# A change to a kernel

A Trainium2 kernel in raw Bass. Each change is traced through the code before it is run; then its result is given, and at the end why.

## The inputs

The reference program's inputs, by name, type and shape:

~~~text
L0_attn_x: float32 [16, 512, 256]
L0_attn_Wq: float32 [256, 256]
L0_attn_bq: float32 [256]
L0_attn_Wk: float32 [256, 256]
L0_attn_bk: float32 [256]
L0_attn_Wv: float32 [256, 256]
L0_attn_bv: float32 [256]
L0_attn_Wo: float32 [256, 256]
L0_ffn_router_w: float32 [8, 256]
L0_ffn_router_b: float32 [8]
L0_ffn_temperature: float32 [1]
L0_ffn_wg: float32 [8, 256, 512]
L0_ffn_wp: float32 [8, 256, 512]
L0_ffn_wo: float32 [8, 512, 256]
~~~

## The kernel

This version passes the check below. Parts that the changes do not touch are left out, as marked.

~~~python
from contextlib import ExitStack
import concourse.bass as bass
from concourse import mybir
ALU = mybir.AluOpType
ACT = mybir.ActivationFunctionType
AX_X = mybir.AxisListType.X
F32 = mybir.dt.float32
U32 = mybir.dt.uint32
BF16 = mybir.dt.bfloat16
P = 128
NEG = -1.0e9
LN_EPS = 1e-5
Q_PART = (0, 0, 1, 0, 2, 1)
# ... lines 14 to 65 stand in the diff
        return sum(jobs_in(i, bank) for i in range(b)) + jobs_before(b, name, arg) + 1
    ahead = jobs_in(0, bank) + jobs_in(1, bank) - 2 * jobs_in(2, bank)
    return b * jobs_in(2, bank) + (ahead + jobs_before(2, name, arg) + 1)
def build(nc, x, Wq, bq, Wk, bk, Wv, bv, Wo, router_w, router_b, temperature, wg, wp, wo, out, dbg=None):
    B, N, E = x.shape
    H, D = 16, E // 16
    NE, _, FF = wg.shape
    KT = E // P
    TT = N // P
    GROUPS, GH = 4, 4
    STEP = GH * TT
    UNITS = GROUPS * STEP
# ... lines 78 to 82 left out
    BATCH_TILES = B * TT
    SCALE = float(D) ** -0.5
    J = BATCH_TILES
    TOP = 2
    REGION = B * N + P
    MIN_TILES = TOP * B * N // P
    NT = (TOP * B * N + NE * (P - 1)) // P
# ... lines 90 to 95 stand in the diff
    with ExitStack() as ctx:
        def sb(name, shape, dt):
# ... lines 98 to 100 left out
        def sem(name):
            return ctx.enter_context(nc.semaphore(name))
# ... lines 103 to 106 left out
        stacks = sb("stacks", [P, 2, H, N], BF16)
# ... lines 108 to 112 left out
        xc = sb("xc", [P, KT, N], F32)
# ... lines 114 to 118 left out
        attc = sb("attc", [P, KT, N], F32)
        xres = sb("xres", [P, TT, E], F32)
        srow = sb("srow", [P, TOP, TT, ROW], F32)
        xn = srow[:, 0, :, 0:E]
# ... lines 123 to 137 left out
        wvT = sb("wvT", [P, KT, E], F32)
        woT = sb("woT", [P, KT, E], F32)
# ... lines 140 to 190 left out
        slots_d = nc.dram_tensor("slots_scratch", (NE * REGION + (NT - MIN_TILES + 1) * P, ROW), F32, kind="Internal").ap()
# ... lines 192 to 207 left out
        ln_done = [sem("ln1_done"), sem("ln2_done")]
# ... lines 209 to 213 left out
        job_full = [sem("job_full0"), sem("job_full1")]
        job_read = [sem("job_read0"), sem("job_read1")]
# ... lines 216 to 222 left out
        base_set = sem("base_set")
        base_stored = sem("base_stored")
# ... lines 225 to 227 left out
        part_max_set, col_max_set = sem("part_max_set"), sem("col_max_set")
# ... lines 229 to 236 left out
        table_set = sem("table_set")
        pads_set = sem("pads_set")
# ... lines 239 to 245 stand in the diff
        tinT_full, tinT_read = sem("tinT_full"), sem("tinT_read")
        g_full, g_read = sem("g_full"), sem("g_read")
# ... lines 248 to 255 left out
        def is_reg(v):
            return not isinstance(v, int)
        def wait(eng, s, v):
            if is_reg(v) or v > 0:
                eng.wait_ge(s, v)
        def wait_apart(eng, s, v):
            wait(eng, s, v)
            if is_reg(v):
                eng.sem_inc(passed, 1)
        def here(b, who):
            return True if is_reg(b) else present(b, who)
        def over_batches(eng, body):
            for b in range(3):
                body(b)
            with eng.Fori(3, B - 1) as b:
# ... lines 271 to 280 stand in the diff
        def _(pe):
            def mm(o, l, r, start=True, stop=True):
                return nc.tensor.matmul(o, l, r, start=start, stop=stop)
            pe.wait_ge(ident_set, 3)
            pe.wait_ge(w_loaded, 16 * 4)
            for m in range(4):
                for e in range(KT):
# ... lines 288 to 295 left out
            pe.wait_ge(w_copied, 7)
            for e in range(KT):
# ... lines 298 to 307 stand in the diff
                    rows16 = o[0:3 * GH, :].bitcast(BF16)
                    for t in range(TT):
                        last = nc.tensor.transpose(rows16[:, t * P:(t + 1) * P],
                                                   mxparts[:, arg % 2, t, :, :].rearrange("p i h -> p (i h)"), identb[:, :])
                elif name in ("q_proj", "k_proj"):
# ... lines 313 to 328 stand in the diff
                        last = nc.tensor.transpose(o[:, t * P:(t + 1) * P], xin[:, t, arg * P:(arg + 1) * P], ident[:, :])
                elif name == "out_rows":
                    bb = b if arg == 0 else b - 1
                    pe.wait_ge(o_read, bb * GROUPS + arg + 1)
# ... lines 333 to 361 stand in the diff
                        last = mm(o[:, 0:NE], ones[:, :], ex[:, t, :], t == 0, t == TT - 1)
                elif name == "ranks":
                    pe.wait_ge(sel_set, b - 1)
# ... lines 365 to 371 stand in the diff
                if s == 0:
                    pe.wait_ge(stack_placed[g], (b + 1) * 16 * 2 * PAIRS)
                    if not is_reg(b) and b == 0:
                        pe.wait_ge(edges_placed, 16 * 7)
                wait(pe, s1_read, n - 1)
                mm(s1[:, s % 2, :], qst[0:MAX_ROW, h, t * P:(t + 1) * P], kst[0:MAX_ROW, h, :]).then_inc(s1_full, 1)
            def score_keys(b, g, u):
                n = b * UNITS + g * STEP + u
# ... lines 380 to 382 left out
                wait(pe, exp_done, n - {0: 1, 1: 4, 2: 4}.get(u, 3) + 1)
                mm(s2[:, u % 3, :], kst[0:SROWS, h, t * P:(t + 1) * P], qst[0:SROWS, h, :]).then_inc(s2_full, 1)
            def weigh_values(b, g, t):
                pe.wait_ge(exp_done, b * UNITS + g * STEP + GH * (t + 1))
                if t == 0:
                    wait(pe, o_read, b * GROUPS + g)
                    name = ("v_proj", g // 2)
                    vb = b
                    wait(pe, job_read[bank_of(*name)], filled(vb, *name))
# ... lines 392 to 395 left out
            def body(b):
                for step in range(GROUPS):
                    g2 = (step + 2) % GROUPS
                    b2 = b if step >= 2 else b - 1
                    g3 = (step + 1) % GROUPS
                    b3 = b if step >= 3 else b - 1
                    do2 = here(b, "cur" if step >= 2 else "prev")
                    do3 = here(b, "cur" if step >= 3 else "prev")
                    for s in range(STEP):
                        if here(b, "cur"):
                            score_max(b, step, s)
                        if do2:
                            score_keys(b2, g2, s)
                        if s == 2 and do3:
# ... lines 410 to 417 stand in the diff
                for t in range(TT):
                    last = nc.tensor.transpose(s1[:, e, t * P:(t + 1) * P], xin[:, t, e * P:(e + 1) * P], ident[:, :])
                last.then_inc(w_turned, 1)
            for qk in range(2):
                w = (wqT, wkT)[qk]
                pe.wait_ge(w_copied, 11)
                for e in range(KT):
                    last = mm(misc[:, qk, :], w[:, e, 0:P], xc[:, e, :], e == 0, e == KT - 1)
# ... lines 426 to 429 left out
            def turn_in(i):
                pe.wait_ge(tin_loaded, 16 * (i + 1))
                wait(pe, tinT_read, i)
# ... lines 433 to 435 left out
            def up(i, w, o, expert, full, read):
                pe.wait_ge(tinT_read, i + 1)
                wait(pe, read, i)
# ... lines 439 to 442 left out
            def turn_hidden(i):
                pe.wait_ge(h_set, i + 1)
                wait(pe, hT_read, i)
# ... lines 446 to 448 left out
            def down(i, expert):
                pe.wait_ge(hT_read, i + 1)
                wait(pe, y_read, i)
# ... lines 452 to 481 left out
        def _(act):
# ... lines 483 to 499 left out
            copy(rwT[:, :, :], s1[:, 0, 0:KT * NE].rearrange("p (k n) -> p k n", k=KT)).then_inc(w_copied, 1)
# ... lines 501 to 503 left out
            for e in range(KT):
                act.wait_ge(w_turned, 10 + e)
                copy(xc[:, e, :], s1[:, e, :]).then_inc(w_copied, 1)
# ... lines 507 to 509 left out
            for qk in range(2):
                act.wait_ge(w_turned, 12 + qk)
                project_out(qk, 0, misc[:, qk, :], qk32[:, qk, 0, :])
                project_out(qk, 0, misc[:, qk, :], parts[:, 0, qk, 0, :]).then_inc(w_copied, 1)
            def job(b, name, arg):
                bank = bank_of(name, arg)
                src = misc[:, bank, :]
                wait_job(act, b, name, arg)
                if name == "max_rows":
                    bb = b if same_batch(arg) else b - 1
                    pg, pb = (arg - 1) % GROUPS, (bb if arg else bb - 1)
                    wait(act, max_placed[pg], (pb + 1) * 16 * 3)
                    last = copy(mrows[:, :], src[0:3 * GH, :].bitcast(BF16)[:, 0:N])
                elif name in ("q_proj", "k_proj"):
                    qk = 0 if name == "q_proj" else 1
                    n = b if arg else b + 1
                    wait(act, parts_set[arg], 2 * n)
                    project_out(qk, arg, src, qk32[:, qk, arg, :])
                    for g in (2 * arg, 2 * arg + 1):
                        wait(act, stack_placed[g], n * 16 * 2 * PAIRS)
# ... lines 530 to 546 stand in the diff
                last.then_inc(job_read[bank], 1)
            def exps(b, g, u):
                n = b * UNITS + g * STEP + u
                t = u // GH
                act.wait_ge(s2_full, n + 1)
                if u % GH == 0:
                    wait(act, pv_part, (b * GROUPS + g) * TT + t - 1)
                nc.scalar.activation(prob[:, t % 2, u % GH, :], s2[:, u % 3, :], ACT.Exp).then_inc(exp_done, 1)
            def outputs(b, g):
# ... lines 556 to 559 left out
                it = pb + 1 if pg else pb
                if is_reg(n) or n > 0:
# ... lines 562 to 579 stand in the diff
                for step in range(GROUPS):
                    g2 = (step + 2) % GROUPS
                    b2 = b if step >= 2 else b - 1
                    g3 = (step + 1) % GROUPS
                    b3 = b if step >= 3 else b - 1
                    for s in range(STEP):
                        if here(b, "cur" if step >= 2 else "prev"):
                            exps(b2, g2, s)
                        if s == 3 and here(b, "cur" if step >= 3 else "prev"):
# ... lines 589 to 595 stand in the diff
                if not last:
                    act.wait_ge(g_full, i + 1)
                    wait(act, h_set, i)
                    nc.scalar.activation(gsb[:, :], s1[:, 0, :], ACT.Relu).then_inc(g_read, 1)
                if not first:
                    act.wait_ge(hT_full, i)
                    wait(act, y_full, i - 1)
# ... lines 603 to 609 left out
        def _(dve):
# ... lines 611 to 617 left out
            def ln_statistics(which, src, b, tiles):
                if 0 in tiles:
                    wait(dve, ln_done[which], b * TT)
                for t in tiles:
                    nc.vector.bn_stats(stats[:, which, t, :], src[:, t, :]).then_inc(ln_stats[which], 1)
            def ln_means(which, b):
                for t in range(TT):
                    wait_apart(dve, ln_stats[which], b * TT + t + 1)
                    nc.vector.bn_aggr(mv[:, which, t, :], stats[:, which, t, :]).then_inc(ln_mean[which], 1)
            def ln_apply(which, dst, src, b, tiles):
                dve.wait_ge(ln_rstd[which], b + 1)
                for t in tiles:
                    nc.vector.tensor_scalar(dst[:, t, :], src[:, t, :], mv[:, which, t, 0:1], rstd[:, which, t:t + 1],
                                            ALU.subtract, ALU.mult).then_inc(ln_done[which], 1)
            def job(b, name, arg):
                bank = bank_of(name, arg)
                src = misc[:, bank, :]
                wait_job(dve, b, name, arg)
                if name == "v_proj":
                    wait(dve, pv_part, ((b - 1) * GROUPS + 2 * arg + 2) * TT)
                    last = nc.vector.tensor_tensor(
# ... lines 639 to 641 left out
                        .broadcast_to([P, TT, 8, D]), ALU.add)
                elif name == "out_rows":
                    bb = b if arg == 0 else b - 1
                    rows = src.rearrange("p (t h d) -> p t h d", t=TT, h=GH)
                    pa, it = (arg - 1) % GROUPS, (b - 1 if arg == 1 else b)
                    if is_reg(b) or b > 1 or (arg, b) not in ((0, 0),):
                        wait(dve, job_read[bank_of("out_rows", pa)], filled(it, "out_rows", pa))
# ... lines 649 to 657 stand in the diff
                        rden[:, :, :].unsqueeze(3).broadcast_to([P, TT, GH, D]), ALU.mult)
                elif name == "att_out":
                    if arg == 0:
                        dve.wait_ge(xres_loaded, 16 * b)
                    last = nc.vector.tensor_tensor(xres[:, 2 * arg:2 * arg + 2, :],
                                                   src.rearrange("p (t e) -> p t e", t=2),
                                                   xres[:, 2 * arg:2 * arg + 2, :], ALU.add)
                elif name == "router":
                    last = tt(sc[:, :, :], src[:, 0:TT * NE].rearrange("p (t n) -> p t n", t=TT), per_expert(rbb[:, :]),
                              ALU.add)
                elif name == "ranks":
                    tt(slotf[:, :, :], src[:, 0:TT * NE].rearrange("p (t n) -> p t n", t=TT),
                       per_expert(next_slot[:, :]), ALU.add).then_inc(slotf_set, 1)
                    dve.wait_ge(slotf_set, b - 1)
                    last = tt(next_slot[:, :], next_slot[:, :], src[:, TT * NE:(TT + 1) * NE], ALU.add)
                last.then_inc(job_read[bank], 1)
            routed = [0]
            ROUTE_LINKS = 29
            def route(n, at):
                def link(ins):
# ... lines 678 to 741 stand in the diff
                    link(red(posf[:, :, :], sel[:, :, :, :], AX_X, ALU.add))
                    nc.vector.tensor_copy(sidx[:, :, :], posf[:, :, :]).then_inc(srow_set, 1)
                    assert routed[0] == ROUTE_LINKS
            def maxima(b, g, s):
                n = b * UNITS + g * STEP + s
                if s == 0:
                    wait(dve, mparts_set, b * GROUPS + g - 1)
# ... lines 749 to 751 left out
            def body(b):
                for step in range(GROUPS):
                    for s in range(STEP):
                        if here(b, "cur"):
                            maxima(b, step, s)
                        at = (step, s)
                        if here(b, "next"):
# ... lines 759 to 762 left out
                            if at == (0, 9):
                                ln_means(0, b + 1)
# ... lines 765 to 785 stand in the diff
            ln_statistics(0, xin, 0, range(TT))
            ln_means(0, 0)
            ln_apply(0, xin, xin, 0, range(TT))
# ... lines 789 to 799 left out
            wait(dve, job_read[bank_of("ranks", 0)], filled(B + 1, "ranks", 0))
# ... lines 801 to 821 left out
            def turn_out(i):
                dve.wait_ge(tinT_full, i + 1)
                nc.vector.tensor_copy(meta[:, 0, :], tin[:, E:E + 2]).then_inc(meta_taken, 1)
                nc.vector.tensor_copy(tinT[:, :, :], s2[:, 2, 0:KT * P].rearrange("p (k n) -> p k n", k=KT))\
                    .then_inc(tinT_read, 1)
            def tile(i, first=False, last=False):
                if not last:
                    dve.wait_ge(p_full, i + 1)
                    dve.wait_ge(g_read, i + 1)
                    wait(dve, hT_full, i)
# ... lines 832 to 834 left out
                if not first:
                    dve.wait_ge(y_full, i)
                    wait(dve, y_added, 16 * (i - 1))
                    nc.vector.tensor_copy(yidx[:, :], meta[:, 2, 0:1]).then_inc(y_read_meta, 1)
                    ts(ysb[:, :], s2[:, 1, 0:E], meta[:, 2, 1:2], None, ALU.mult).then_inc(y_read, 1)
# ... lines 840 to 858 left out
        def _(pool):
# ... lines 860 to 867 left out
            nc.gpsimd.memset(edge[:, K_LAST, N - 1:N], 1.0).then_inc(edge_set, 1)
# ... lines 869 to 871 left out
            nc.gpsimd.memset(edge[:, Q_LAST, N - 1:N], NEG).then_inc(edge_set, 1)
            def rsqrt(which, b):
                wait_apart(pool, ln_mean[which], TT * (b + 1))
                nc.gpsimd.tensor_scalar(varp[:, which, :], mv[:, which, :, 1], LN_EPS, None, ALU.add)\
                    .then_inc(ln_varp[which], 1)
                wait_apart(pool, ln_varp[which], b + 1)
                nc.gpsimd.tensor_tensor(rstd[:, which, :], varp[:, which, :], nhalf[:, :], ALU.pow)\
                    .then_inc(ln_rstd[which], 1)
# ... lines 880 to 885 left out
            def split_qk(b, m, qk):
                n = 4 * b + 2 * m + qk
                if is_reg(n) or n > 0:
                    if qk == 1:
                        wait_apart(pool, parts_set[m], 2 * b + 1)
                    elif m == 1:
                        wait_apart(pool, parts_set[0], 2 * b + 2)
                    else:
                        wait_apart(pool, parts_set[1], 2 * b)
                hi, mid, lo = (parts[:, m, qk, i, :] for i in range(3))
                split_rest(qk32[:, qk, m, :], hi, mid, lo, rest[:, :], split_step, parts_set[m], n)
            def split_max(b, g):
                n = GROUPS * b + g
                value = mx[:, g % 2, :, :]
                hi, mid, lo = (mxparts[:, g % 2, :, i, :] for i in range(3))
                if is_reg(n) or n > 1:
                    pg, it = {0: (2, b - 1), 1: (3, b), 2: (0, b), 3: (1, b)}[g]
                    wait_apart(pool, job_full[bank_of("max_rows", pg)], filled(it, "max_rows", pg))
                wait_apart(pool, mparts_set, n)
                wait_apart(pool, s1_read, b * UNITS + STEP * (g + 1))
                nc.gpsimd.tensor_copy(hi, value).then_inc(mhigh_set, 1)
                wait_apart(pool, mhigh_set, n + 1)
                split_rest(value, hi, mid, lo, mxleft[:, :, :], msplit_step, mparts_set, n)
            pool.wait_ge(const_set, 2)
            rsqrt(0, 0)
            for qk in range(2):
                pool.wait_ge(w_copied, 12 + qk)
                split_qk(0, 0, qk)
            def scatter(n, c):
                if c == 0:
# ... lines 916 to 950 stand in the diff
            nc.gpsimd.affine_select(out=lower[:, :], in_=ones[:, :], compare_op=ALU.is_gt, fill=0.0, base=0,
                                    pattern=[[1, P]], channel_multiplier=-1).then_inc(route_const, 1)
            nc.gpsimd.memset(chosen[:, :, :], 0.0).then_inc(route_const, 1)
            for o, pattern, base, mult in (
                    (srow[:, 0, :, E], [[P, TT]], -N, 1), (srow[:, 1, :, E], [[P, TT]], -N, 1),
# ... lines 956 to 958 left out
                    (padrow[:, E:E + 1], [[1, 1]], B * N, 1)):
# ... lines 960 to 967 left out
            def add(i):
# ... lines 969 to 971 left out
                nc.gpsimd.indirect_dma_start(out, bass.IndirectOffsetOnAxis(ap=yidx[:, :], axis=0), ysb[:, :], None,
                                             compute_op=ALU.add).then_inc(y_added, 16)
            pool.wait_ge(base_stored, 16 * (B + 1))
# ... lines 975 to 979 left out
        def _(sp):
            def rows(t, b):
                return t[bass.ds(b * N, N), :].rearrange("(t p) e -> p t e", p=P)
# ... lines 983 to 985 left out
            sp.dma_start(xin[:, :, :], rows(x_flat, 0)).then_inc(x_loaded, 16)
# ... lines 987 to 993 left out
            with nc.allow_non_contiguous_dma("rows for all partitions"):
                sp.dma_start(bvb[:, :], bv.unsqueeze(0).broadcast_to([P, E])).then_inc(small_loaded, 16)
# ... lines 996 to 1003 left out
            def place_stack(b, g):
                m, half = g // 2, g % 2
                wait_apart(sp, parts_set[m], 2 * (b + 1))
                wait_apart(sp, s2_full, (b - 1) * UNITS + (g + 1) * STEP)
                for qk, (dst, pick) in enumerate(((qst, Q_PART), (kst, K_PART))):
                    for c in range(PAIRS):
                        sp.dma_start(dst[c * D:(c + 1) * D, GH * g:GH * (g + 1), :],
                                     parts[64 * half:64 * half + 64, m, qk, pick[c], :]).then_inc(stack_placed[g], 16)
            def place_max(b, g):
                it = b + 1 if g == 3 else b
                wait_apart(sp, job_read[bank_of("max_rows", g)], filled(it, "max_rows", g))
                for i in range(3):
                    sp.dma_start(qst[MAX_ROW + i:MAX_ROW + i + 1, GH * g:GH * (g + 1), :],
                                 mrows[GH * i:GH * (i + 1), :]).then_inc(max_placed[g], 16)
            def body(b):
                if here(b, "next"):
                    if is_reg(b) or b > 0:
                        wait_apart(sp, job_full[bank_of("x_cols", 1)], filled(b - 1, "x_cols", 1))
                    else:
                        sp.wait_ge(w_turned, 11)
                    sp.dma_start(xin[:, :, :], rows(x_flat, b + 1)).then_inc(x_loaded, 16)
                if here(b, "cur"):
# ... lines 1026 to 1047 stand in the diff
            sp.wait_ge(iota_set, IOTAS)
            for i in range(8):
                sp.dma_start(slots_d[NE * REGION + i * P:NE * REGION + (i + 1) * P, :], padrow[:, :]).then_inc(beyond_placed, 16)
            sp.dma_start(out[B * N:B * N + P, :], padrow[:, 0:E]).then_inc(base_stored, 16)
# ... lines 1052 to 1058 stand in the diff
            def load_tile(i):
                if is_reg(i) or i > 0:
                    wait_apart(sp, tinT_full, i)
                    wait_apart(sp, meta_taken, i)
                slot = sp.value_load(tabu[0:1, 0, bass.ds(i, 1)], min_val=0, max_val=slots_d.shape[0] - P)
                sp.dma_start(tin[:, :], slots_d[bass.ds(slot, P), :]).then_inc(tin_loaded, 16)
# ... lines 1065 to 1067 left out
            sp.wait_ge(base_stored, 16 * (B + 1))
# ... lines 1069 to 1088 left out
~~~

## The check

Each version is built for the chip and then run in the instruction-level simulator with its race detector on. The run must end, and the outputs must be finite and agree with the reference within bounds. A version can fail by a data race, a semaphore race, a deadlock, NaN or inf, wrong values, a read of memory that it has not written, or a refusal by the build. The simulator fills memory that was never written with NaN and refuses most reads of bytes that still belong to an earlier tile.

## Change 1, to the kernel above

~~~diff
--- before.py
+++ after.py
@@ -14,52 +14,50 @@
 K_PART = (0, 1, 0, 2, 0, 1)
 PAIRS = len(Q_PART)
 MISC = [
-    (0, 3, "max_rows", 3, "act", "prev"),
-    (0, 4, "q_proj", 1, "act", "cur"),
-    (0, 6, "k_proj", 1, "act", "cur"),
-    (0, 8, "col_sums", 0, "act", "routed"),
-    (0, 9, "out_rows", 1, "dve", "prev"),
-    (1, 2, "col_sums", 1, "act", "routed"),
-    (1, 3, "max_rows", 0, "act", "cur"),
-    (1, 5, "v_proj", 0, "dve", "cur"),
-    (1, 9, "out_rows", 2, "dve", "prev"),
-    (1, 12, "col_sums", 2, "act", "routed"),
-    (2, 3, "max_rows", 1, "act", "cur"),
-    (2, 4, "v_proj", 1, "dve", "cur"),
-    (2, 5, "x_cols", 0, "act", "next"),
-    (2, 6, "ranks", 0, "dve", "routed"),
-    (2, 7, "x_cols", 1, "act", "next"),
-    (2, 9, "out_rows", 3, "dve", "prev"),
-    (2, 10, "q_proj", 0, "act", "next"),
-    (2, 11, "k_proj", 0, "act", "next"),
-    (2, 12, "att_cols", 0, "act", "prev"),
-    (2, 13, "att_cols", 1, "act", "prev"),
-    (3, 0, "att_out", 0, "dve", "prev"),
-    (3, 1, "att_out", 1, "dve", "prev"),
-    (3, 3, "max_rows", 2, "act", "cur"),
-    (3, 9, "out_rows", 0, "dve", "cur"),
-    (3, 11, "xn_cols", 0, "act", "prev"),
-    (3, 12, "xn_cols", 1, "act", "prev"),
-    (3, 14, "router", 0, "dve", "prev"),
+    ("q_proj", 1, 0, "act", "cur", (0, 1, 3, 4)),
+    ("xn_cols", 0, 1, "act", "routed", (5,)),
+    ("xn_cols", 1, 0, "act", "routed", (7,)),
+    ("max_rows", 3, 1, "act", "prev", (7,)),
+    ("router", 0, 1, "dve", "routed", (9,)),
+    ("k_proj", 1, 0, "act", "cur", (9, 11, 12, 13)),
+    ("out_rows", 1, 1, "dve", "prev", (11,)),
+    ("v_proj", 0, 0, "dve", "cur", (15, 17, 19, 21)),
+    ("col_sums", 0, 1, "act", "routed", (21,)),
+    ("max_rows", 0, 1, "act", "cur", (23,)),
+    ("out_rows", 2, 1, "dve", "prev", (25,)),
+    ("v_proj", 1, 0, "dve", "cur", (29, 31, 33, 35)),
+    ("col_sums", 1, 1, "act", "routed", (32,)),
+    ("max_rows", 1, 1, "act", "cur", (35,)),
+    ("x_cols", 0, 1, "act", "next", (37,)),
+    ("x_cols", 1, 0, "act", "next", (38,)),
+    ("out_rows", 3, 1, "dve", "prev", (39,)),
+    ("q_proj", 0, 0, "act", "next", (41, 43, 44, 45)),
+    ("col_sums", 2, 1, "act", "routed", (43,)),
+    ("att_cols", 0, 1, "act", "prev", (45,)),
+    ("att_cols", 1, 1, "act", "prev", (47,)),
+    ("k_proj", 0, 0, "act", "next", (47, 48, 49, 51)),
+    ("att_out", 0, 1, "dve", "prev", (52, 53, 55, 56)),
+    ("ranks", 0, 0, "dve", "routed", (54,)),
+    ("att_out", 1, 0, "dve", "prev", (57, 59, 60, 61)),
+    ("out_rows", 0, 1, "dve", "cur", (58,)),
+    ("max_rows", 2, 1, "act", "cur", (60,)),
 ]
 def same_batch(arg):
     return arg < 3
 def present(b, who):
     return {"cur": b < 16, "prev": 0 < b < 17, "next": b < 15, "routed": b > 1}[who]
 def bank_of(name, arg):
-    return [(n, a) for _, _, n, a, _, _ in MISC].index((name, arg)) % 2
+    return next(bank for n, a, bank, _, _, _ in MISC if (n, a) == (name, arg))
 def jobs_before(b, name, arg):
     n = 0
-    for i, (_, _, other, a, _, who) in enumerate(MISC):
-        if who == "next" and (other, a) == (name, arg) and not present(b, who):
-            raise ValueError("no such job")
+    for other, a, bank, _, who, _ in MISC:
         if (other, a) == (name, arg):
             return n
-        if i % 2 == bank_of(name, arg) and present(b, who):
+        if bank == bank_of(name, arg) and present(b, who):
             n += 1
     raise ValueError(name)
 def jobs_in(b, bank):
-    return sum(1 for i, j in enumerate(MISC) if i % 2 == bank and present(b, j[5]))
+    return sum(1 for _, _, bk, _, who, _ in MISC if bk == bank and present(b, who))
 def filled(b, name, arg):
     bank = bank_of(name, arg)
     if isinstance(b, int):
@@ -90,6 +88,8 @@
     ROW = E + 2
     ITERS = 3
     IOTAS = 9
+    ROUTE_START = 12
+    PERIOD = 11
     FT = FF // P
     assert out.shape[0] == B * N + P
     assert (B, TT, KT, H) == (16, 4, 2, 16)
@@ -239,7 +239,7 @@
         pad_placed = sem("pad_placed")
         beyond_placed = sem("beyond_placed")
         srow_set = sem("srow_set")
-        srow_placed = sem("srow_placed")
+        srow_placed = [sem("srow_placed0"), sem("srow_placed1")]
         up_loaded = sem("up_loaded")
         down_loaded = sem("down_loaded")
         tin_loaded = sem("tin_loaded")
@@ -271,10 +271,12 @@
                 body(b)
             for b in range(B - 1, B + 2):
                 body(b)
-        def jobs(b, step, slot, engine=None, late=0):
-            at = STEP * step + slot - late
-            return [(n, a) for st, sl, n, a, e, who in MISC
-                    if STEP * st + sl == at and engine in (None, e) and here(b, who)]
+        def emptied(b, at, engine):
+            return [(n, a) for n, a, _, e, who, places in MISC
+                    if places[-1] + 1 == at and e == engine and here(b, who)]
+        def wait_other(eng, sems, b, name, arg, bank):
+            if bank_of(name, arg) != bank:
+                wait(eng, sems[bank_of(name, arg)], filled(b, name, arg))
         def wait_job(eng, b, name, arg):
             wait(eng, job_full[bank_of(name, arg)], filled(b, name, arg))
         @block.tensor
@@ -298,10 +300,11 @@
                 last = nc.tensor.transpose(s1[:, 0, e * NE:(e + 1) * NE], rw[:, e * P:(e + 1) * P], ident[0:NE, 0:NE])
             last.then_inc(w_turned, 1)
             pe.wait_ge(w_copied, 9)
-            def job(b, name, arg):
+            def job(b, name, arg, piece, pieces):
                 bank = bank_of(name, arg)
                 o = misc[:, bank, :]
-                wait(pe, job_read[bank], filled(b, name, arg) - 1)
+                if piece == 0:
+                    wait(pe, job_read[bank], filled(b, name, arg) - 1)
                 if name == "max_rows":
                     bb = b if same_batch(arg) else b - 1
                     pe.wait_ge(mparts_set, bb * GROUPS + arg + 1)
@@ -313,16 +316,16 @@
                     w = wqT if name == "q_proj" else wkT
                     bx = b if arg else b + 1
                     xb = b if arg == 0 else b - 1
-                    if is_reg(b) or xb >= 0:
-                        wait(pe, job_read[bank_of("x_cols", 0)], filled(xb, "x_cols", 0))
-                        wait(pe, job_read[bank_of("x_cols", 1)], filled(xb, "x_cols", 1))
+                    if piece == 0 and (is_reg(b) or xb >= 0):
+                        for k in range(KT):
+                            wait_other(pe, job_read, xb, "x_cols", k, bank)
+                    half, e = slice(piece // KT * (N // 2), (piece // KT + 1) * (N // 2)), piece % KT
+                    last = mm(o[:, half], w[:, e, arg * P:(arg + 1) * P], xc[:, e, half], e == 0, e == KT - 1)
+                elif name == "v_proj":
+                    t = piece
                     for e in range(KT):
-                        last = mm(o, w[:, e, arg * P:(arg + 1) * P], xc[:, e, :], e == 0, e == KT - 1)
-                elif name == "v_proj":
-                    for t in range(TT):
-                        for e in range(KT):
-                            last = mm(o[:, t * P:(t + 1) * P], xc[:, e, t * P:(t + 1) * P],
-                                      wvT[:, e, arg * P:(arg + 1) * P], e == 0, e == KT - 1)
+                        last = mm(o[:, t * P:(t + 1) * P], xc[:, e, t * P:(t + 1) * P],
+                                  wvT[:, e, arg * P:(arg + 1) * P], e == 0, e == KT - 1)
                 elif name == "x_cols":
                     pe.wait_ge(ln_done[0], (b + 2) * TT)
                     for t in range(TT):
@@ -333,29 +336,28 @@
                     for t in range(TT):
                         last = nc.tensor.transpose(o[:, t * P:(t + 1) * P], o32[:, t * P:(t + 1) * P], ident[:, :])
                 elif name == "att_cols":
-                    wait(pe, job_read[bank_of("out_rows", 3)], filled(b, "out_rows", 3))
+                    wait_other(pe, job_read, b, "out_rows", 3, bank)
                     for t in range(TT):
                         last = nc.tensor.transpose(o[:, t * P:(t + 1) * P], att[:, t, arg * P:(arg + 1) * P], ident[:, :])
                 elif name == "att_out":
-                    for k in range(KT):
-                        wait(pe, job_read[bank_of("att_cols", k)], filled(b, "att_cols", k))
-                    for t in range(2):
-                        for k in range(KT):
-                            last = mm(o[:, t * E:(t + 1) * E], attc[:, k, (2 * arg + t) * P:(2 * arg + t + 1) * P],
-                                      woT[:, k, :], k == 0, k == KT - 1)
+                    if piece == 0:
+                        wait_other(pe, job_read, b, "att_cols", 1, bank)
+                    t, k = piece // KT, piece % KT
+                    last = mm(o[:, t * E:(t + 1) * E], attc[:, k, (2 * arg + t) * P:(2 * arg + t + 1) * P],
+                              woT[:, k, :], k == 0, k == KT - 1)
                 elif name == "xn_cols":
-                    pe.wait_ge(ln_done[1], b * TT)
+                    pe.wait_ge(ln_done[1], (b - 1) * TT)
                     for t in range(TT):
                         last = nc.tensor.transpose(o[:, t * P:(t + 1) * P], xn[:, t, arg * P:(arg + 1) * P], ident[:, :])
                 elif name == "router":
                     for k in range(KT):
-                        wait(pe, job_read[bank_of("xn_cols", k)], filled(b, "xn_cols", k))
+                        wait_other(pe, job_read, b, "xn_cols", k, bank)
                     for t in range(TT):
                         for k in range(KT):
                             last = mm(o[:, t * NE:(t + 1) * NE], xnc[:, k, t * P:(t + 1) * P], rwT[:, k, :],
                                       k == 0, k == KT - 1)
                 elif name == "col_sums":
-                    if not is_reg(b) and b == 2:
+                    if not is_reg(b) and b == 2 and arg == 0:
                         pe.wait_ge(route_const, 4)
                     pe.wait_ge(col_exp_set, (b - 2) * ITERS + arg + 1)
                     for t in range(TT):
@@ -365,7 +367,8 @@
                     mm(o[:, 0:(TT + 1) * NE], lower[:, :], chosen[:, :, :], True, False)
                     for t in range(1, TT + 1):
                         last = mm(o[:, t * NE:(TT + 1) * NE], ones[:, :], chosen[:, 0:TT + 1 - t, :], False, t == TT)
-                last.then_inc(job_full[bank], 1)
+                if piece == pieces - 1:
+                    last.then_inc(job_full[bank], 1)
             def score_max(b, g, s):
                 n = b * UNITS + g * STEP + s
                 h, t = GH * g + s // TT, s % TT
@@ -410,8 +413,9 @@
                             weigh_values(b3, g3, TT - 1)
                         if s in (6, 10, 14) and do2:
                             weigh_values(b2, g2, (s - 6) // 4)
-                        for name, arg in jobs(b, step, s):
-                            job(b, name, arg)
+                        for name, arg, _, _, who, places in MISC:
+                            if STEP * step + s in places and here(b, who):
+                                job(b, name, arg, places.index(STEP * step + s), len(places))
             pe.wait_ge(const_set, 2)
             for e in range(KT):
                 pe.wait_ge(ln_done[0], TT)
@@ -530,17 +534,15 @@
                     last = project_out(qk, arg, src, parts[:, arg, qk, 0, :])
                 elif name == "x_cols":
                     last_use = ("v_proj", 1)
-                    wait(act, job_full[bank_of(*last_use)], filled(b, *last_use))
+                    wait_other(act, job_full, b, *last_use, bank)
                     last = copy(xc[:, arg, :], src)
                 elif name == "att_cols":
                     if is_reg(b) or b > 1:
-                        prev = ("att_out", 1)
-                        wait(act, job_full[bank_of(*prev)], filled(b - 1, *prev))
+                        wait_other(act, job_full, b - 1, "att_out", 1, bank)
                     last = copy(attc[:, arg, :], src)
                 elif name == "xn_cols":
-                    if is_reg(b) or b > 1:
-                        prev = ("router", 0)
-                        wait(act, job_full[bank_of(*prev)], filled(b - 1, *prev))
+                    if is_reg(b) or b > 2:
+                        wait_other(act, job_full, b - 1, "router", 0, bank)
                     last = copy(xnc[:, arg, :], src)
                 elif name == "col_sums":
                     last = nc.scalar.activation(col_log[:, :], src[:, 0:NE], ACT.Ln)
@@ -562,18 +564,19 @@
                     wait(act, job_full[bank_of("out_rows", pg)], filled(it, "out_rows", pg))
                 copy(o32[:, :], pv[:, :]).then_inc(o_read, 1)
             def route(n, at):
-                it = at // 10
-                if it < ITERS:
-                    if at % 10 == 1:
+                at -= ROUTE_START
+                it = at // PERIOD
+                if 0 <= it < ITERS:
+                    if at % PERIOD == 1:
                         act.wait_ge(less_row_max, n * ITERS + it + 1)
                         nc.scalar.activation(ex[:, :, :], sc[:, :, :], ACT.Exp).then_inc(row_exp_set, 1)
-                    if at % 10 == 3:
+                    if at % PERIOD == 3:
                         act.wait_ge(row_sum_set, n * ITERS + it + 1)
                         nc.scalar.activation(row_log[:, :], row_red[:, :], ACT.Ln).then_inc(row_log_set, 1)
-                    if at % 10 == 7:
+                    if at % PERIOD == 7:
                         act.wait_ge(less_col_max, n * ITERS + it + 1)
                         nc.scalar.activation(ex[:, :, :], sc[:, :, :], ACT.Exp).then_inc(col_exp_set, 1)
-                elif at == 10 * ITERS + 1:
+                elif at == PERIOD * ITERS + 1:
                     act.wait_ge(balanced, n + 1)
                     nc.scalar.activation(gates[:, :, :], sc[:, :, :], ACT.Exp).then_inc(gates_set, 1)
             def body(b):
@@ -589,7 +592,7 @@
                             outputs(b3, g3)
                         if here(b, "routed"):
                             route(b - 2, STEP * step + s)
-                        for name, arg in jobs(b, step, s, "act", late=1):
+                        for name, arg in emptied(b, STEP * step + s, "act"):
                             job(b, name, arg)
             over_batches(act, body)
             def tile(i, first=False, last=False):
@@ -649,9 +652,7 @@
                     nc.vector.reciprocal(rden[:, :, :], rows[:, :, :, D]).then_inc(rden_set, 1)
                     dve.wait_ge(rden_set, bb * GROUPS + arg + 1)
                     if arg == 0 and (is_reg(bb) or bb > 0):
-                        prev = ("att_cols", 1)
-                        for k in range(KT):
-                            wait(dve, job_full[bank_of("att_cols", k)], filled(b, "att_cols", k))
+                        wait_other(dve, job_full, b, "att_cols", 1, bank)
                     last = nc.vector.tensor_tensor(
                         att[:, :, arg * GH * D:(arg + 1) * GH * D].rearrange("p t (h d) -> p t h d", h=GH),
                         rows[:, :, :, 0:D],
@@ -678,64 +679,66 @@
                     routed[0] += 1
                     ins.then_inc(route_chain, 1)
                     dve.wait_ge(route_chain, n * ROUTE_LINKS + routed[0])
+                at -= ROUTE_START
                 if at == 0:
                     routed[0] = 0
-                    wait(dve, job_read[bank_of("router", 0)], filled(n + 1, "router", 0))
+                    wait(dve, job_read[bank_of("router", 0)], filled(n + 2, "router", 0))
                     link(ts(sc[:, :, :], sc[:, :, :], tinv[:, 0:1], None, ALU.mult))
-                it = at // 10
-                if at % 10 == 0 and 0 < it <= ITERS:
+                it = at // PERIOD
+                if at % PERIOD == 0 and 0 < it <= ITERS:
                     wait(dve, job_read[bank_of("col_sums", it - 1)], filled(n + 2, "col_sums", it - 1))
                     last = tt(sc[:, :, :], sc[:, :, :], per_expert(col_log[:, :]), ALU.subtract)
                     if it < ITERS:
                         link(last)
                     else:
                         last.then_inc(balanced, 1)
-                if it < ITERS:
+                if 0 <= it < ITERS:
                     done = n * ITERS + it + 1
-                    if at % 10 == 0:
+                    if at % PERIOD == 0:
                         link(red(row_red[:, :], sc[:, :, :], AX_X, ALU.max))
                         tt(sc[:, :, :], sc[:, :, :], along(row_red[:, :]), ALU.subtract).then_inc(less_row_max, 1)
-                    if at % 10 == 2:
+                    if at % PERIOD == 2:
                         dve.wait_ge(row_exp_set, done)
                         red(row_red[:, :], ex[:, :, :], AX_X, ALU.add).then_inc(row_sum_set, 1)
-                    if at % 10 == 4:
+                    if at % PERIOD == 4:
                         dve.wait_ge(row_log_set, done)
                         link(tt(sc[:, :, :], sc[:, :, :], along(row_log[:, :]), ALU.subtract))
                         red(col_red[:, 0, :], sc[:, :, :].rearrange("p t e -> p e t"), AX_X, ALU.max)\
                             .then_inc(part_max_set, 1)
-                    if at % 10 == 6:
+                    if at % PERIOD == 6:
                         dve.wait_ge(col_max_set, done)
                         tt(sc[:, :, :], sc[:, :, :], per_expert(col_red[:, 1, :]), ALU.subtract).then_inc(less_col_max, 1)
-                if at == 28:
+                if at == 15:
+                    wait(dve, srow_placed[1], 16 * TT * n)
                     nc.vector.tensor_copy(srow[:, 1, :, 0:E], srow[:, 0, :, 0:E]).then_inc(srow_set, 1)
-                if at == 32:
+                if at == 35:
                     dve.wait_ge(gates_set, n + 1)
                     link(red(row_red[:, :], gates[:, :, :], AX_X, ALU.add))
                     link(ts(row_red[:, :], row_red[:, :], 1e-8, None, ALU.add))
                     link(nc.vector.reciprocal(row_red[:, :], row_red[:, :]))
                     link(tt(gates[:, :, :], gates[:, :, :], along(row_red[:, :]), ALU.mult))
-                if at in (33, 35):
-                    c = (at - 33) // 2
+                if at in (36, 38):
+                    c = (at - 36) // 2
                     if c:
                         link(nc.vector.scalar_tensor_tensor(out=gates[:, :, :], in0=sel[:, 0, :, :], scalar=-4.0,
                                                             in1=gates[:, :, :], op0=ALU.mult, op1=ALU.add))
                     link(red(topv[:, c, :], gates[:, :, :], AX_X, ALU.max))
                     link(tt(match[:, :, :], gates[:, :, :], along(topv[:, c, :]), ALU.is_equal))
-                if at in (34, 36):
-                    c = (at - 34) // 2
+                if at in (37, 39):
+                    c = (at - 37) // 2
                     link(tt(match[:, :, :], match[:, :, :], per_expert(rev[:, :]), ALU.mult))
                     link(red(row_red[:, :], match[:, :, :], AX_X, ALU.max))
                     link(tt(sel[:, c, :, :], along(row_red[:, :]), per_expert(rev[:, :]), ALU.is_equal))
-                if at == 37:
+                if at == 40:
                     tt(chosen[:, 0:TT, :], sel[:, 0, :, :], sel[:, 1, :, :], ALU.add).then_inc(sel_set, 1)
-                if at == 38:
+                if at == 41:
                     link(tt(row_red[:, :], topv[:, 0, :], topv[:, 1, :], ALU.add))
                     link(ts(row_red[:, :], row_red[:, :], 1e-8, None, ALU.add))
                     link(nc.vector.reciprocal(row_red[:, :], row_red[:, :]))
                     tt(srow[:, :, :, E + 1], topv[:, :, :], row_red[:, :].unsqueeze(1).broadcast_to([P, TOP, TT]),
                        ALU.mult).then_inc(srow_set, 1)
                     ts(srow[:, :, :, E], srow[:, :, :, E], float(N), None, ALU.add).then_inc(srow_set, 1)
-                if at == 40:
+                if at == 44:
                     dve.wait_ge(slotf_set, n + 1)
                     link(tt(sel[:, :, :, :], sel[:, :, :, :],
                             slotf[:, :, :].unsqueeze(1).broadcast_to([P, TOP, TT, NE]), ALU.mult))
@@ -765,21 +768,22 @@
                             if at in ((1, 7), (1, 11)):
                                 ln_apply(0, xin, xin, b + 1, ((0, 1) if s == 7 else (2, 3)))
                         if here(b, "prev"):
-                            if at in ((3, 3), (3, 4)):
-                                i = s - 3
+                            if at in ((3, 10), (3, 15)):
+                                i = (s - 10) // 5
                                 wait(dve, job_read[bank_of("att_out", i)], filled(b, "att_out", i))
                                 ln_statistics(1, xres, b - 1, (2 * i, 2 * i + 1))
-                            if at == (3, 5):
-                                ln_means(1, b - 1)
-                            if at == (3, 7):
-                                if is_reg(b) or b > 1:
-                                    dve.wait_ge(srow_placed, 16 * TOP * TT * (b - 1))
-                                    dve.wait_ge(base_set, b - 1)
+                        if here(b, "routed"):
+                            if at == (0, 0):
+                                ln_means(1, b - 2)
+                            if at == (0, 2):
+                                if is_reg(b) or b > 2:
+                                    dve.wait_ge(srow_placed[0], 16 * TT * (b - 2))
+                                    dve.wait_ge(base_set, b - 2)
                                     wait(dve, job_full[bank_of("xn_cols", 1)], filled(b - 1, "xn_cols", 1))
-                                ln_apply(1, xn, xres, b - 1, range(TT))
+                                ln_apply(1, xn, xres, b - 2, range(TT))
                         if here(b, "routed"):
                             route(b - 2, STEP * step + s)
-                        for name, arg in jobs(b, step, s, "dve", late=1):
+                        for name, arg in emptied(b, STEP * step + s, "dve"):
                             job(b, name, arg)
             dve.wait_ge(small_loaded, 16 * 12)
             dve.wait_ge(x_loaded, 16)
@@ -916,35 +920,35 @@
                     wait_apart(pool, srow_set, 4 * (n + 1))
                 for t in range(TT):
                     nc.gpsimd.indirect_dma_start(slots_d, bass.IndirectOffsetOnAxis(ap=sidx[:, c, t:t + 1], axis=0),
-                                                 srow[:, c, t, :], None).then_inc(srow_placed, 16)
+                                                 srow[:, c, t, :], None).then_inc(srow_placed[c], 16)
             def body(b):
                 for at in range(GROUPS * STEP):
-                    if here(b, "routed") and at in (5, 15, 25):
-                        wait_apart(pool, part_max_set, (b - 2) * ITERS + at // 10 + 1)
+                    if at == 1 and here(b, "routed"):
+                        rsqrt(1, b - 2)
+                    if at == 2 and here(b, "prev"):
+                        split_max(b - 1, 3)
+                    if at == 4 and here(b, "routed"):
+                        wait_apart(pool, ln_done[1], TT * (b - 1))
+                        nc.gpsimd.tensor_tensor(xres[:, :, :], xres[:, :, :], xn[:, :, :], ALU.add).then_inc(base_set, 1)
+                    if at in (6, 18) and here(b, "cur"):
+                        qk, name = ((0, "q_proj"), (1, "k_proj"))[(at - 6) // 12]
+                        wait_apart(pool, job_read[bank_of(name, 1)], filled(b, name, 1))
+                        split_qk(b, 1, qk)
+                    if at == 13 and here(b, "next"):
+                        rsqrt(0, b + 1)
+                    if at in (17, 28, 39) and here(b, "routed"):
+                        it = (at - ROUTE_START) // PERIOD
+                        wait_apart(pool, part_max_set, (b - 2) * ITERS + it + 1)
                         nc.gpsimd.partition_all_reduce(col_red[:, 1, :], col_red[:, 0, :], P, bass.bass_isa.ReduceOp.max)\
                             .then_inc(col_max_set, 1)
-                    if here(b, "routed") and at == 42:
-                        scatter(b - 2, 0)
-                        scatter(b - 2, 1)
-                    if at == 1 and here(b, "prev"):
-                        split_max(b - 1, 3)
-                    if at in (17, 33, 49) and here(b, "cur"):
+                    if at in (22, 33, 51) and here(b, "cur"):
                         split_max(b, at // STEP - 1)
-                    if at in (5, 7) and here(b, "cur"):
-                        qk, name = ((0, "q_proj"), (1, "k_proj"))[(at - 5) // 2]
-                        wait_apart(pool, job_read[bank_of(name, 1)], filled(b, name, 1))
-                        split_qk(b, 1, qk)
-                    if at == 10 and here(b, "next"):
-                        rsqrt(0, b + 1)
-                    if at in (50, 52) and here(b, "next"):
-                        qk, name = ((0, "q_proj"), (1, "k_proj"))[(at - 50) // 2]
+                    if at in (47, 53) and here(b, "next"):
+                        qk, name = ((0, "q_proj"), (1, "k_proj"))[(at - 47) // 6]
                         wait_apart(pool, job_read[bank_of(name, 0)], filled(b, name, 0))
                         split_qk(b + 1, 0, qk)
-                    if at == 51 and here(b, "prev"):
-                        rsqrt(1, b - 1)
-                    if at == 56 and here(b, "prev"):
-                        wait_apart(pool, ln_done[1], TT * b)
-                        nc.gpsimd.tensor_tensor(xres[:, :, :], xres[:, :, :], xn[:, :, :], ALU.add).then_inc(base_set, 1)
+                    if at in (57, 61) and here(b, "routed"):
+                        scatter(b - 2, 0 if at == 57 else 1)
             nc.gpsimd.memset(ones[:, :], 1.0).then_inc(route_const, 1)
             nc.gpsimd.memset(padrow[:, :], 0.0).then_inc(route_const, 1)
             pool.wait_ge(route_const, 2)
@@ -1026,22 +1030,22 @@
                     place_stack(b, 1)
                 if here(b, "prev"):
                     place_max(b - 1, 3)
+                if here(b, "routed"):
+                    wait_apart(sp, base_set, b - 1)
+                    sp.dma_start(rows(out, b - 2), xres[:, :, :]).then_inc(base_stored, 16)
                 if here(b, "cur"):
                     place_stack(b, 2)
                     place_max(b, 0)
-                    place_stack(b, 3)
-                    place_max(b, 1)
                 if here(b, "prev"):
                     wait_apart(sp, base_stored, 16 * b)
                     sp.dma_start(xres[:, :, :], rows(x_flat, b - 1)).then_inc(xres_loaded, 16)
+                if here(b, "cur"):
+                    place_stack(b, 3)
+                    place_max(b, 1)
                 if here(b, "next"):
                     place_stack(b + 1, 0)
                 if here(b, "cur"):
                     place_max(b, 2)
-                if here(b, "prev"):
-                    wait_apart(sp, ln_done[1], TT * b)
-                    wait_apart(sp, base_set, b)
-                    sp.dma_start(rows(out, b - 1), xres[:, :, :]).then_inc(base_stored, 16)
             place_stack(0, 0)
             sp.dma_start(wgs[:, :, :], wg.rearrange("n (k p) f -> p (n k) f", p=P)).then_inc(up_loaded, 16)
             sp.dma_start(wps[:, :, :], wp.rearrange("n (k p) f -> p (n k) f", p=P)).then_inc(up_loaded, 16)
@@ -1052,7 +1056,8 @@
             over_batches(sp, body)
             sp.wait_ge(s2_full, B * UNITS)
             sp.dma_start(wos, wo.rearrange("n (f p) e -> p (n f) e", p=P)).then_inc(down_loaded, 16)
-            sp.wait_ge(srow_placed, 16 * TOP * TT * B)
+            for c in range(TOP):
+                sp.wait_ge(srow_placed[c], 16 * TT * B)
             sp.wait_ge(pad_placed, 16 * NE)
             sp.wait_ge(beyond_placed, 16 * 8)
             sp.wait_ge(table_set, 1)
~~~

### Trace

1. The diff, in order.
   - `MISC` becomes (name, arg, bank, engine, who, places). `xn_cols` and `router` move from "prev" to "routed". `bank_of`, `jobs_before` and `jobs_in` read the bank field.
   - `ROUTE_START = 12` and `PERIOD = 11` are added. `srow_placed` becomes two semaphores.
   - `emptied` and `wait_other` replace `jobs`.
   - PE jobs run in pieces; `job_full` is incremented on the last piece. Waits within one bank are dropped.
   - ACT: WAR waits go through `wait_other`, and the routing slots shift.
   - DVE: routing shifts, LN2 statistics move to slots 58 and 63, and mean and apply move to slots 0 and 2 of the next trip. A wait on `srow_placed[1]` is added.
   - Pool: new slots, and the scatters are split (57, 61).
   - SP: the `out` store moves early in the next trip, and the `xres` load moves before `place_stack(b, 3)`.

2. Job order per bank.
   - Bank 0: q1 0-4, xn1 7, k1 9-13, v0 15-21, v1 29-35, x1 38, q0 41-45, k0 47-51, ranks 54, att_out1 57-61.
   - Bank 1: xn0 5, max3 7, router 9, out1 11, col0 21, max0 23, out2 25, col1 32, max1 35, x0 37, out3 39, col2 43, att0 45, att1 47, att_out0 52-56, out0 58, max2 60.
   - No job interleaves with another in its bank, and list order equals slot order, so `filled` counts correctly. There are 27 entries, as before. Last emptying slot: 62, below 64.

3. Trips are 0-2, the register loop 3-14, then 15, 16, 17. "routed" holds for 2..17, which is 16 batches. `jobs_in` is constant over 2..14, so the register formula holds, for `b - 1` = 2 as well.

4. Pieces. KT = 2, so q/k pieces 0..3 give halves 0, 0, 1, 1 with e = 0, 1, 0, 1. Piece 2 starts a second group in the bank. The Trainium skill says of PSUM that such a start clears written bits over the whole 2 KiB bank, not data. Half 0 is already complete, so nothing is lost. `v_proj` has 4 pieces = TT, and `att_out` pieces give (t, k) with a complete pair per t. Matmuls complete in program order, so one increment on the last piece covers the others.

5. Does PE overwrite the prologue's `misc` banks now that q1 starts at slot 0? `score_max` precedes it and waits `stack_placed[0]`, which follows `parts_set[0]` 2, which follows Pool's `w_copied` 13. Both prologue banks have been read by then.

6. Dropped same-bank waits.
   - q0 (bank 0) needs x0 (bank 1, explicit wait) and x1 (bank 0, directly before it; covered by `filled - 1`). q1 at b uses xb = b-1 likewise.
   - `att_cols` needs the `out_rows` jobs, all in bank 1 and earlier.
   - att_out0 follows att1 in bank 1; att_out1 waits explicitly.
   - `router` waits explicitly for xn1; xn0 is in its own bank.

7. WAR on the copies. `xc`: x0 waits v1 in the other bank; x1 is behind v1 in bank 0. `attc`: both wait att_out1 of b-1 in bank 0. `xnc`: xn1 waits router of b-1, and xn0 shares its bank. The guard `b > 2` fits, since trip 1 has no router. `att`: out_rows 0 at 58 comes after att1 at 47 in bank 1.

8. LN2. Statistics at 58 and 63 follow att_out emptied at 57 and 62, each behind a `job_read` wait. Batch b-2 is applied at slot 2, so `ln_done[1]` reaches (b-1)·4, which xn_cols and Pool wait for. Pool's rsqrt is at 1, after DVE's means at 0. The count `base_set` >= b-2 covers batches up to b-3, as needed before `xn` is overwritten.

9. `xres`. The pad-row store gives `base_stored` 16. At b = 1 the load waits 16; at b = 2 the store waits `base_set` 1, reaches 32, and the load waits 32. At b = 16 the load waits 256; after 17 the total is 272 = 16·(B+1). Is the removed `ln_done` wait missed? `base_set` comes from Pool after `wait_apart(pool, ln_done[1], TT * (b - 1))`, so it is implied. `att_out` still waits `xres_loaded` 16·b.

10. `srow`. LN writes half 0 after `srow_placed[0]` 64·(b-2), all four scatters of each earlier batch. The copy to half 1 at slot 27 waits `srow_placed[1]` 64·n. The columns E and E+1 (slot 53) and `sidx` (slot 56) come after both waits. Each waited value is the total issued so far, so no later DMA can fill it. `srow_set` is incremented 4 times per batch: slots 27, 53 twice and 56; the scatter at 57 waits 4(n+1). Does the copy read `xn` before it lands on the same engine? DVE waited router's `job_full` at slot 10, and PE had waited `ln_done`, so that closes it.

11. Routing. `sc` is written at slot 10 and read at 12 behind `filled(n + 2, ...)`, which is trip b. Columns: ACT exp at 19, 30, 41; PE sums at 21, 32, 43; ACT log at 22, 33, 44; DVE at 23, 34, 45. Pool max at 17, 28, 39 gives it = 0, 1, 2, between DVE's 16/18, 27/29, 38/40. Gates: DVE 45, ACT 46, DVE 47. Select 52, ranks 54, emptied 55, slots 56. Links: 1 + 3 + 2 + 3 + 4 + 2 + 3 + 6 + 3 + 2 = 29, equal to `ROUTE_LINKS`. Negative `at` is guarded by `0 <= it`.

12. Deadlock on Pool, DVE or ACT? split_max for groups 3, 0, 1, 2 runs at 2, 22, 33, 51; PE needs them at 7, 23, 35, 60, and DVE's `maxima` needs them at 16, 32, 48 and the next 0. split_qk runs at 6, 18, 47, 53 after emptying at 5, 14, 46, 52. v1, emptied at 36, needs the last weighing at 34. Each PE wait looks to an earlier slot, to Pool at an earlier one, or to SP's DMAs, traced next.

13. SP order. The store needs Pool slot 4; `place_stack(b, 2)` needs Pool 18 and keys to slot 15, due at 32; `place_max(b, 0)` follows 24, due at 32. Then come the load, stack 3 (keys to 31, due 48), max 1 (36, due 48), next stack 0 (53, due 64) and max 2 (61, due 64). ACT's max2 at 61 waits for place_max 1, earlier in SP's order. No cycle appears.

14. Left out: the aliasing of `wos` and the tile-phase buffers, and DVE's wait for the iotas. The printed lines show no conflict there. No sizeable allocation is added.

15. The riskiest new access is LN2 writing `xn` at slot 2 while half 1's scatters from slot 61 may still run. They read `srow[:, 1]`, and half 0 is closed by `dve.wait_ge(srow_placed[0], 16 * TT * (b - 2))`. No fault was found, so the forecast is a pass, with residual risk in the unseen lines.

Verdict before the run: it passes the check (chance of passing: 84 in 100).

### Result

The version passed the check.

## Why change 1 passed

A near version deadlocked:

~~~text
DeadlockException: Deadlock detected!
simulate(): machine quiescent with 14 timeline(s) still parked — deadlock:
  Core 0: DVE waits for an instruction of its own.
  The program has branches, so an instruction said to be still to come may never run.
  Core 0: DVE is stuck at I-5511 (TensorTensor, kernel.py:743): slotf_set (Sem165) is 0 and must be >= 1. DVE I-5517 (TensorTensor, kernel.py:670) would add 1, but comes 3 instructions after this wait, on the same engine; 4 more instructions would add to it.
  Core 0: ACT is stuck at I-3962 (Activation, kernel.py:5
~~~

From that version to this one:

~~~diff
--- before.py
+++ after.py
@@ -739,5 +739,5 @@
                        ALU.mult).then_inc(srow_set, 1)
                     ts(srow[:, :, :, E], srow[:, :, :, E], float(N), None, ALU.add).then_inc(srow_set, 1)
-                if at == 43:
+                if at == 44:
                     dve.wait_ge(slotf_set, n + 1)
                     link(tt(sel[:, :, :, :], sel[:, :, :, :],
~~~

A tight place is on DVE, between the rank results and the slot indices. PE issues `ranks` at slot 54, and `places[-1] + 1 == at` puts its emptying at slot 55. Only that job increments `slotf_set`. In each slot, DVE's body calls `route(b - 2, STEP * step + s)` before the loop over `emptied(...)`.

The passing version has `if at == 44:`. With `ROUTE_START = 12` this is slot 56, so `dve.wait_ge(slotf_set, n + 1)` comes after the job of slot 55 in DVE's program.

The near version has `if at == 43:`, which is slot 55 itself. There the wait precedes its own producer on one in-order queue. The message shows this for the first routed batch: DVE stuck with `slotf_set (Sem165) is 0 and must be >= 1`, while DVE I-5517 "would add 1, but comes 3 instructions after this wait, on the same engine".

The deciding rule is that an engine cannot pass its own wait when the needed increment stands later in its own stream. It follows from the code's order and the message states it. The stalled ACT is likely a consequence; its message is cut off. The simulator pass settles nothing about the chip.

The trace in hindsight. The forecast was right. Step 11 decided it with "ranks 54, emptied 55, slots 56", and those three slots recount correctly. It did not say that `route` runs before the emptied jobs within a slot, which is why the one-slot gap is required. Step 12 asked about deadlock but did not test `slotf_set`. The link count of 29 and the final `base_stored` of 272 also recount. Step 14 rested on left-out lines about the tile-phase buffers and the iotas; the pass settles those for this simulator run only. The riskiest access named in step 15 was a different one; it is closed by the line quoted there, and a version without that wait was not run.

To carry over. When a slot schedule is shifted, convert each wait and its same-engine producer to absolute slots, then check the call order inside a shared slot: here `route` precedes the emptied jobs, so the slot-index wait must fall at least one slot after `ranks` is emptied.
